# A change to a kernel

A Trainium2 kernel in Tile. Each change is traced through the code before it is run; then its result is given, and at the end why.

## The inputs

From the reference program:

~~~python
kernel_name = 'mk_recurrent_d1_jaxref_r4_5720d6'
~~~

The reference program's inputs, by name, type and shape:

~~~text
L0_attn_x: float32 [2, 2048, 256]
L0_attn_Ws: float32 [16, 256]
L0_attn_bs: float32 [16]
L0_attn_Wi: float32 [16, 256]
L0_attn_bi: float32 [16]
L0_attn_Wo: float32 [256, 16]
L0_attn_bo: float32 [256]
L0_attn_Wg: float32 [256, 256]
L0_attn_bg: float32 [256]
L0_attn_ln_w: float32 [256]
L0_attn_ln_b: float32 [256]
L0_attn_A: float32 [16, 16]
L0_ffn_input_ids: int32 [2, 128]
L0_ffn_gate_w: float32 [16, 256]
L0_ffn_gate_b: float32 [16]
L0_ffn_w13: float32 [16, 256, 256]
L0_ffn_w2: float32 [16, 256, 128]
L0_ffn_w13_s: float32 [256, 256]
L0_ffn_w2_s: float32 [256, 128]
~~~

## The kernel

This version passes the check below.

~~~python
from contextlib import ExitStack
import concourse.bass as bass
import concourse.tile as tile
from concourse import mybir
from concourse.masks import make_identity, make_upper_triangular
from concourse._compat import with_exitstack
F32 = mybir.dt.float32
F16 = mybir.dt.float16
I32 = mybir.dt.int32
U32 = mybir.dt.uint32
AF = mybir.ActivationFunctionType
ALU = mybir.AluOpType
AX = mybir.AxisListType
LN_EPS = 1e-5
TOPK = 4
ROUTE_SCALE = 2.5
WARM = (8, 1)
KEEP = 8
PACES = (0.5, 0.6, 0.55)
NPACE = (0.5, 0.9)
FPACE = (0.9, 0.8)
RPACE = (0.8, 0.4)
LATER = 2
SPACE = 0.5
RSQRT_GUESS = 1597463007.0
@with_exitstack
def kernel_body(
    ctx: ExitStack,
    tc: tile.TileContext,
    x: bass.AP,
    WsT: bass.AP,
    bs: bass.AP,
    WiT: bass.AP,
    bi: bass.AP,
    WoT: bass.AP,
    bo: bass.AP,
    WgT: bass.AP,
    bg: bass.AP,
    ln_w: bass.AP,
    ln_b: bass.AP,
    AT: bass.AP,
    gwT: bass.AP,
    gb: bass.AP,
    w13T: bass.AP,
    w2T: bass.AP,
    w13sT: bass.AP,
    w2sT: bass.AP,
    out: bass.AP,
):
    nc = tc.nc
    B, S, D = x.shape
    N = AT.shape[0]
    E = gwT.shape[1]
    I = w2T.shape[1]
    P = 128
    NC = D // P
    NG = 4
    J = B * S // (NG * P)
    L = 32
    LATE = 12
    CH = P * J // L
    T = 2 * P
    STARTS = (0, J, 20, 28)
    JT = [b - a for a, b in zip(STARTS, STARTS[1:] + (NG * J,))]
    RP = [jt * P for jt in JT]
    NT = [jt * TOPK + E for jt in JT]
    MT = [40, 56, 42, 24]
    PARTS = range(len(JT))
    JM, NM = max(JT), max(NT)
    FETCH = (7, 9, 0, 1)
    ONE = N
    assert B == 2 and NC == 2 and I == P and J == 8 and N == 16 and max(RP) <= 4096
    const = ctx.enter_context(tc.tile_pool(name="const", bufs=1))
    keep = ctx.enter_context(tc.tile_pool(name="keep", bufs=4))
    work = ctx.enter_context(tc.tile_pool(name="work", bufs=2))
    small = ctx.enter_context(tc.tile_pool(name="small", bufs=1))
    ps_gu = ctx.enter_context(tc.tile_pool(name="ps_gu", bufs=2, space=bass.MemoryType.PSUM))
    ps_y = ctx.enter_context(tc.tile_pool(name="ps_y", bufs=2, space=bass.MemoryType.PSUM))
    ps_t = ctx.enter_context(tc.tile_pool(name="ps_t", bufs=2, space=bass.MemoryType.PSUM))
    ps_r = ctx.enter_context(tc.tile_pool(name="ps_r", bufs=1, space=bass.MemoryType.PSUM))
    ps_b = ctx.enter_context(tc.tile_pool(name="ps_b", bufs=1, space=bass.MemoryType.PSUM))
    dram = ctx.enter_context(tc.tile_pool(name="dram", bufs=1, space=bass.MemoryType.DRAM))
    ctx.enter_context(tc.manual_schedule())
    def quarter(t, g):
        half = S // 2
        return t[g // 2, (g % 2) * half : (g % 2 + 1) * half, :].rearrange("(p j) d -> p j d", j=J)
    def place(g, j):
        i = g * J + j
        h = max(h for h in PARTS if STARTS[h] <= i)
        return h, i - STARTS[h]
    def within(g, j0, j1):
        while j0 < j1:
            h, at = place(g, j0)
            j2 = min(j1, j0 + JT[h] - at)
            yield h, at, j0, j2
            j0 = j2
    xs, ys, scattered = {}, {}, {}
    for h in PARTS:
        xs[h] = dram.tile([(NT[h] + E) * P, D], F32, tag=f"xs{h}", name=f"xs_{h}")
        ys[h] = dram.tile([NT[h] * P, D], F32, tag=f"ys{h}", name=f"ys_{h}")
        scattered[h] = []
    def pair_of(rows, t):
        return rows.rearrange("(t p) d -> p t d", p=P)[:, t : t + 2, :]
    def one_of(rows, t):
        return rows[t * P : (t + 1) * P, :]
    xn = {}
    def home(shape, name, *keys):
        at = PLACES[keys]
        return keep.tile(shape, F32, tag=f"big{at}", name=name, bufs=1)
    PLACES = {("xn", g): g for g in range(NG)}
    PLACES.update({("xnT", g): NG + g for g in range(NG)})
    PLACES.update({("gate", 0): 2 * NG, ("gate", 1): NG, ("gate", 2): NG + 1, ("gate", 3): NG + 2})
    PLACES.update({("oh", h): 2 * NG + 1 for h in PARTS})
    def load_x(g):
        xn[g] = home([P, J, D], f"xn_{g}", "xn", g)
        for j in range(0, J, 2):
            nc.sync.dma_start(out=xn[g][:, j : j + 2, :], in_=quarter(x, g)[:, j : j + 2, :])
    warm = const.tile([P, 1], F32, name="warm")
    nc.vector.memset(warm, 0.0)
    nc.scalar.activation(warm, warm, AF.Silu)
    load_x(0)
    gw = const.tile([P, NC, E], F32, name="gw")
    nc.scalar.dma_start(out=gw, in_=gwT.rearrange("(c p) e -> p c e", p=P))
    gbb = const.tile([P, E], F32, name="gbb")
    nc.scalar.dma_start(out=gbb, in_=gb.broadcast_to([P, E]))
    lnw = const.tile([P, NC, 1], F32, name="lnw")
    nc.scalar.dma_start(out=lnw, in_=ln_w.rearrange("(c p) o -> p c o", p=P))
    wsw = const.tile([P, NC, N], F32, name="wsw")
    nc.scalar.dma_start(out=wsw, in_=WsT.rearrange("(c p) n -> p c n", p=P))
    wiw = const.tile([P, NC, N], F32, name="wiw")
    nc.scalar.dma_start(out=wiw, in_=WiT.rearrange("(c p) n -> p c n", p=P))
    lnb = const.tile([P, NC, 1], F32, name="lnb")
    nc.scalar.dma_start(out=lnb, in_=ln_b.rearrange("(c p) o -> p c o", p=P))
    wg = const.tile([P, NC, D], F32, name="wg")
    nc.scalar.dma_start(out=wg, in_=WgT.rearrange("(c p) e -> p c e", p=P))
    brow = work.tile([1, D + 2 * N], F32, tag="yt", name="brow")
    nc.scalar.dma_start(out=brow[:, 0:D], in_=bg)
    nc.scalar.dma_start(out=brow[:, D : D + N], in_=bs)
    nc.scalar.dma_start(out=brow[:, D + N : D + 2 * N], in_=bi)
    gin = const.tile([P, NC, E + N], F32, name="gin")
    ident = const.tile([P, P], F32, name="ident")
    make_identity(nc, ident)
    ones = const.tile([P, P], F32, name="ones")
    nc.gpsimd.memset(ones, 1.0)
    iota_e = const.tile([P, E, JM], F16, name="iota_e")
    nc.gpsimd.iota(iota_e, pattern=[[1, E], [0, JM]], base=0, channel_multiplier=0,
                   allow_small_or_imprecise_dtypes=True)
    iota_p = const.tile([P, 1], F32, name="iota_p")
    nc.gpsimd.iota(iota_p, pattern=[[1, 1]], base=0, channel_multiplier=1,
                   allow_small_or_imprecise_dtypes=True)
    before = const.tile([P, P], F32, name="before")
    make_upper_triangular(nc, before, diag=False)
    going = {}
    for n in sorted(set(JT)):
        going[n] = const.tile([P, E, n], F16, name=f"going_{n}")
        nc.gpsimd.memset(going[n], 1.0)
        nc.gpsimd.memset(going[n][:, :, 0:1], 0.0)
    u_tok = const.tile([P, J, NG, 32], F32, name="u_tok")
    nc.gpsimd.memset(u_tok, 0.0)
    nc.gpsimd.memset(u_tok[:, :, :, ONE : ONE + 1], 40.0)
    a_bd = const.tile([P, P], F32, name="a_bd")
    nc.gpsimd.memset(a_bd, 0.0)
    h_in = const.tile([P, CH], F32, name="h_in")
    nc.gpsimd.memset(h_in, 0.0)
    tick = const.tile([1, 1], F32, name="tick")
    bcat = const.tile([P, D + N], F32, name="bcat")
    w13s = const.tile([P, NC, 2 * I], F32, name="w13s")
    w2s = const.tile([P, D], F32, name="w2s")
    w13 = const.tile([P, E, NC, 2 * I], F32, name="w13")
    w2 = const.tile([P, E, D], F32, name="w2")
    wob = const.tile([P, D], F32, name="wob")
    def load_shared():
        nc.sync.dma_start(out=w13s, in_=w13sT.rearrange("(c p) f -> p c f", p=P))
        nc.sync.dma_start(out=w2s, in_=w2sT)
    def load_experts():
        for e in range(0, E, 4):
            for c in range(NC):
                nc.sync.dma_start(
                    out=w13[:, e : e + 4, c, :],
                    in_=w13T[e : e + 4, c * P : (c + 1) * P, :].rearrange("e p f -> p e f"),
                )
            nc.sync.dma_start(
                out=w2[:, e : e + 4, :], in_=w2T[e : e + 4].rearrange("e p f -> p e f")
            )
    def load_others():
        for g in range(NG):
            nc.sync.dma_start(out=a_bd[32 * g : 32 * g + N, 32 * g : 32 * g + N], in_=AT)
            nc.sync.dma_start(out=wob[32 * g : 32 * g + N, :], in_=WoT)
            nc.sync.dma_start(out=wob[32 * g + ONE : 32 * g + ONE + 1, :], in_=bo)
    def input_weights():
        nc.vector.tensor_copy(gin[:, :, 0:E], gw)
        nc.vector.tensor_add(wsw, wsw, wiw)
        for c in range(NC):
            nc.vector.tensor_scalar_mul(gin[:, c, E : E + N], wsw[:, c, :], lnw[:, c, :])
    def weights():
        nc.vector.tensor_add(brow[:, D : D + N], brow[:, D : D + N], brow[:, D + N : D + 2 * N])
        lnb_r = work.tile([P, NC, P], F32, tag="yt", name="lnb_r")
        for c in range(NC):
            nc.scalar.activation(lnb_r[:, c, :], ones, AF.Copy, scale=lnb[:, c, :])
        yield 0.6
        pb = ps_t.tile([P, 512], F32, tag="xt", name="pb")
        for rhs, w, at in ((wg, D, 0), (wsw, N, D)):
            for c in range(NC):
                nc.tensor.matmul(
                    pb[:, at : at + w], lhsT=lnb_r[:, c, :], rhs=rhs[:, c, :],
                    start=(c == 0), stop=False,
                )
            nc.tensor.matmul(
                pb[:, at : at + w], lhsT=ones[0:1, :], rhs=brow[:, at : at + w],
                start=False, stop=True,
            )
        nc.scalar.copy(bcat, pb[:, 0 : D + N])
        for c in range(NC):
            nc.scalar.activation(wg[:, c, :], wg[:, c, :], AF.Copy, scale=lnw[:, c, :])
        yield 1.0
    gate, hhs, sc, rs2, xnT = {}, {}, {}, {}, {}
    def rsqrt(rs, v, h):
        bits = small.tile(list(v.shape), I32, tag="bits", name="bits")
        t = small.tile(list(v.shape), F32, tag="t", name="t")
        nc.vector.tensor_single_scalar(bits, v.bitcast(I32), 1, op=ALU.logical_shift_right)
        nc.vector.tensor_scalar_mul(h, v, -0.5)
        nc.vector.tensor_scalar(rs.bitcast(I32), bits, -1.0, RSQRT_GUESS, ALU.mult, ALU.add)
        for _ in range(3):
            yield 0.5
            nc.vector.tensor_mul(t, rs, rs)
            nc.vector.tensor_mul(t, t, h)
            nc.vector.scalar_tensor_tensor(rs, t, 1.5, rs, ALU.add, ALU.mult)
        yield 0.2
    def norms(segs, hurry=False):
        tiles = [(g, j) for g, j0, j1 in segs for j in range(j0, j1)]
        n, name = len(tiles), "_".join(f"{g}{j0}" for g, j0, _ in segs)
        st = small.tile([P, n, 6], F32, tag="st", name=f"st_{name}")
        mv = small.tile([P, n, 2], F32, tag="mv", name=f"mv_{name}")
        for i, (g, j) in enumerate(tiles):
            nc.vector.bn_stats(st[:, i, :], xn[g][:, j, :])
            nc.vector.bn_aggr(mv[:, i, :], st[:, i, :])
            if i % 2:
                yield 1.1
        v = small.tile([P, 2, n], F32, tag="v", name=f"v_{name}")
        h = small.tile([P, 2, n], F32, tag="h", name=f"h_{name}")
        rs = small.tile([P, 2, n], F32, tag="rs", name=f"rs_{name}", bufs=4)
        i = 0
        for g, j0, j1 in segs:
            rs2[g, j0, j1] = rs[:, 1, i : i + j1 - j0]
            for j in range(j0, j1):
                rs2[g, j] = rs[:, 1, i : i + 1]
                i += 1
        def second():
            nc.vector.reciprocal(v[:, 1, :], v[:, 0, :])
            nc.vector.tensor_mul(v[:, 1, :], v[:, 1, :], mv[:, :, 1])
            nc.vector.tensor_scalar_add(v[:, 1, :], v[:, 1, :], LN_EPS)
        nc.vector.tensor_scalar_add(v[:, 0, :], mv[:, :, 1], LN_EPS)
        if hurry:
            yield from rsqrt(rs[:, 0, :], v[:, 0, :], h[:, 0, :])
        else:
            second()
            yield from rsqrt(rs, v, h)
            shift = small.tile([P, n], F32, tag="shift", name=f"shift_{name}")
            nc.vector.scalar_tensor_tensor(
                shift, mv[:, :, 0], -1.0, rs[:, 0, :], ALU.mult, ALU.mult
            )
        for i, (g, j) in enumerate(tiles):
            if hurry or i % 2:
                nc.vector.tensor_scalar(
                    xn[g][:, j, :], xn[g][:, j, :], mv[:, i, 0:1], rs[:, 0, i : i + 1],
                    ALU.subtract, ALU.mult,
                )
            else:
                nc.scalar.activation(
                    xn[g][:, j, :], xn[g][:, j, :], AF.Identity,
                    bias=shift[:, i : i + 1], scale=rs[:, 0, i : i + 1],
                )
            if i % 2:
                yield 0.7
        if hurry:
            input_weights()
            second()
            yield from rsqrt(rs[:, 1, :], v[:, 1, :], h[:, 1, :])
    def turn_x(g, jj):
        pt = ps_t.tile([P, NC, T], F32, tag="xt", name=f"pt_{g}_{jj}")
        for c in range(NC):
            for b in range(2):
                nc.tensor.transpose(
                    pt[:, c, b * P : (b + 1) * P], xn[g][:, jj + b, c * P : (c + 1) * P], ident
                )
        nc.scalar.copy(xnT[g][:, jj // 2], pt)
    def scores_of(h, at, n):
        if h not in sc:
            sc[h] = small.tile([P, JT[h], E], F32, tag=f"sc{h}", name=f"sc_{h}")
        return sc[h][:, at : at + n, :]
    inputs_of = {}
    def front(g, j0=0, j1=J):
        pg = ps_b.tile([P, J, E + N], F32, tag="tab", name=f"pg_{g}_{j0}")
        if g not in xnT:
            xnT[g] = home([P, J // 2, NC, T], f"xnT_{g}", "xnT", g)
        turn_x(g, j0)
        yield 0.5
        if g == 0:
            for jj in range(j0, j1, 2):
                if jj + 2 < j1:
                    turn_x(g, jj + 2)
                    yield 0.5
                for b in range(2):
                    for c in range(NC):
                        nc.tensor.matmul(
                            pg[:, jj + b, :], lhsT=xnT[g][:, jj // 2, c, b * P : (b + 1) * P],
                            rhs=gin[:, c, :], start=(c == 0), stop=(c == NC - 1),
                        )
                yield 0.4
            got = pg.rearrange("p (q b) n -> p q b n", b=2)
        else:
            for jj in range(j0 + 2, j1, 2):
                turn_x(g, jj)
                yield 0.5
            W = E + N
            up = pg.rearrange("p j n -> p (j n)")
            for c in range(NC):
                for q in range(J // 2):
                    nc.tensor.matmul(
                        up[q * W : (q + 1) * W, :], lhsT=gin[:, c, :], rhs=xnT[g][:, q, c, :],
                        start=(c == 0), stop=(c == NC - 1),
                    )
            sT = work.tile([P, 2, P], F32, tag="hh", name=f"sT_{g}")
            nc.scalar.copy(sT, up.rearrange("p (b t) -> p b t", b=2))
            yield 1.0
            ps = ps_t.tile([P, 2, J // 2, W], F32, tag="xt", name=f"ps_{g}")
            for b in range(2):
                nc.tensor.transpose(ps[:, b].rearrange("p q n -> p (q n)"), sT[:, b, :], ident)
            got = ps.rearrange("p b q n -> p q b n")
        for h, at, a, b in within(g, j0, j1):
            nc.scalar.activation(
                scores_of(h, at, b - a).rearrange("p (q b) n -> p q b n", b=2),
                got[:, a // 2 : b // 2, :, 0:E], AF.Tanh, scale=0.5,
            )
        if g == 0:
            us = small.tile([P, J, N], F32, tag="us", name="us")
            nc.scalar.copy(us.rearrange("p (q b) n -> p q b n", b=2), got[:, :, :, E : E + N])
            inputs_of[0] = us.rearrange("p (q b) n -> p q b n", b=2)
        else:
            inputs_of[g] = got[:, :, :, E : E + N]
            inputs(g)
        yield 0.6
    def inputs(g):
        u = u_tok[:, :, g, 0:N]
        nc.vector.tensor_mul(
            u.rearrange("p (q b) n -> p q b n", b=2), inputs_of[g],
            rs2[g, 0, J].rearrange("p (q b) -> p q b", b=2).unsqueeze(3).broadcast_to([P, J // 2, 2, N]),
        )
        nc.vector.tensor_add(
            u, u, bcat[:, D : D + N].unsqueeze(1).broadcast_to([P, J, N])
        )
    def project(g, early=False, j0=0, j1=J):
        if g not in gate:
            gate[g] = home([P, J, D], f"gate_{g}", "gate", g)
            hhs[g] = keep.tile([P, J * P], F32, tag="hhs", name=f"hhs_{g}")
        xT = {j: xnT[g][:, j // 2] for j in range(j0, j1, 2)}
        for j in range(j0, j1, 2):
            for b in range(2):
                pc = ps_y.tile([P, 512], F32, tag="y", name=f"pc_{g}_{j}_{b}")
                for c in range(NC):
                    nc.tensor.matmul(
                        pc[:, 0:D], lhsT=xT[j][:, c, b * P : (b + 1) * P], rhs=wg[:, c, :],
                        start=(c == 0), stop=(c == NC - 1),
                    )
                if early:
                    nc.scalar.copy(gate[g][:, j + b, :], pc[:, 0:D])
                yield 0.9
                if not early:
                    biased(g, j + b, pc[:, 0:D])
            hh = hhs[g][:, j * P : (j + 2) * P]
            for i in range(2):
                gu = ps_gu.tile([P, 512], F32, tag="gu", name=f"gus_{g}_{j}_{i}")
                for c in range(NC):
                    nc.tensor.matmul(
                        gu[:, 0:T], lhsT=w13s[:, c, i * I : (i + 1) * I], rhs=xT[j][:, c, :],
                        start=(c == 0), stop=(c == NC - 1),
                    )
                if i == 0:
                    nc.scalar.activation(hh, gu[:, 0:T], AF.Silu)
                yield 0.9
            nc.vector.tensor_mul(hh, gu[:, 0:T], hh)
            if not early:
                opened(g, j)
            yield 0.8
    def biased(g, j, v):
        nc.vector.scalar_tensor_tensor(
            gate[g][:, j, :], v, rs2[g, j], bcat[:, 0:D], ALU.mult, ALU.add
        )
    def opened(g, j):
        nc.scalar.activation(
            gate[g][:, j : j + 2, :], gate[g][:, j : j + 2, :], AF.Tanh, scale=0.5
        )
    def late(g, j0, j1):
        for j in range(j0, j1, 2):
            for b in range(2):
                biased(g, j + b, gate[g][:, j + b, :])
            opened(g, j)
            yield 1.0
    wk, texp, rows_at, i8 = {}, {}, {}, {}
    odd = const.tile([1, len(JT) + 1], F32, name="odd")
    routed, placed = set(), set()
    iota_e1 = const.tile([P, E], F32, name="iota_e1")
    nc.gpsimd.iota(iota_e1, pattern=[[1, E]], base=0, channel_multiplier=0,
                   allow_small_or_imprecise_dtypes=True)
    own = const.tile([P, E], F32, name="own")
    nc.gpsimd.memset(own, 1.0)
    nc.gpsimd.affine_select(own, own, pattern=[[-P // E, E]], compare_op=ALU.is_ge, fill=0.0,
                            base=0, channel_multiplier=1)
    nc.gpsimd.affine_select(own, own, pattern=[[P // E, E]], compare_op=ALU.is_ge, fill=0.0,
                            base=P // E - 1, channel_multiplier=-1)
    eighth = {}
    for h in PARTS:
        eighth[h] = const.tile([P, 2], F32, name=f"eighth_{h}")
        nc.gpsimd.iota(eighth[h], pattern=[[1, 2]], base=NT[h] * P // 8, channel_multiplier=2,
                       allow_small_or_imprecise_dtypes=True)
    def apart(ins, group):
        tc.declare_no_dep(ins, group=group, reason="rows differ")
        tc.add_to_no_dep_group(group, ins)
        nc.gpsimd.memset(tick, 0.0)
    def fill_first():
        source = u_tok.rearrange("p j g n -> p (j g n)")
        n = source.shape[1] // D
        for rows, t0 in ((xs[0], 0), (ys[0], MT[0] // n * n)):
            for t in range(t0, NT[0], 2 * n):
                nc.sync.dma_start(
                    out=rows[t * P : (t + 2 * n) * P, :].rearrange(
                        "(q p t) d -> p q (t d)", p=P, t=n
                    ),
                    in_=source.unsqueeze(1).broadcast_to([P, 2, n * D]),
                )
    def fill_behind(h):
        for rows, t0 in ((xs[h], TOPK * JT[h]), (ys[h], MT[h])):
            for t in range(t0, NT[h], J):
                n = min(J, NT[h] - t)
                nc.sync.dma_start(
                    out=rows[t * P : (t + n) * P, :].rearrange("(t p) d -> p t d", p=P),
                    in_=xn[0][:, 0:n, :],
                )
    def fill(h, at8):
        for i in range(2):
            ins = nc.gpsimd.indirect_dma_start(
                out=xs[h].rearrange("(r e) d -> r (e d)", e=8), in_offset=None,
                out_offset=bass.IndirectOffsetOnAxis(ap=at8[:, i : i + 1], axis=0),
                in_=xn[0].rearrange("p j d -> p (j d)"),
            )
            apart(ins.ins, f"fill{h}")
    def best(g):
        for h, at, a, b in within(g, 0, J):
            n = b - a
            s = sc[h][:, at : at + n, :]
            if h not in i8:
                i8[h] = small.tile([P, JT[h], 8], U32, tag=f"i8{h}", name=f"i8_{h}")
            nc.vector.tensor_scalar(s, s, 0.5, 0.5, ALU.mult, ALU.add)
            bia = small.tile([P, J, E], F32, tag="bia", name=f"bia_{g}_{a}")
            m8 = small.tile([P, J, 8], F32, tag="m8", name=f"m8_{g}_{a}")
            nc.vector.tensor_add(bia[:, 0:n], s, gbb.unsqueeze(1).broadcast_to([P, n, E]))
            yield 0.4
            for j in range(0, n, 4):
                for jj in range(j, min(j + 4, n)):
                    nc.vector.max(m8[:, jj, :], bia[:, jj, :])
                for jj in range(j, min(j + 4, n)):
                    nc.vector.max_index(i8[h][:, at + jj, :], m8[:, jj, :], bia[:, jj, :])
                yield 1.0
    def route(h):
        s, jt, ntile = sc[h], JT[h], NT[h]
        f8 = small.tile([P, TOPK, jt], F16, tag="f8", name=f"f8_{h}")
        nc.vector.tensor_copy(f8, i8[h][:, :, 0:TOPK].rearrange("p j k -> p k j"))
        both = home([P, (TOPK * 3 + 3) * E * jt // 2], f"oh_{h}", "oh", h)
        tmp = both[:, 0 : TOPK * E * jt].rearrange("p (k e j) -> p k e j", k=TOPK, e=E)
        halves = both[:, TOPK * E * jt :].bitcast(F16).rearrange("p (k e j) -> p k e j", k=TOPK + 3, e=E)
        oh, half, mask = halves[:, 0:TOPK], halves[:, TOPK : TOPK + 2], halves[:, TOPK + 2]
        nc.vector.tensor_tensor(
            oh, f8.unsqueeze(2).broadcast_to([P, TOPK, E, jt]),
            iota_e[:, :, 0:jt].unsqueeze(1).broadcast_to([P, TOPK, E, jt]), ALU.is_equal,
        )
        yield 0.05 * jt
        nc.vector.tensor_add(half, oh[:, 0:2], oh[:, 2:4])
        nc.vector.tensor_add(mask, half[:, 0], half[:, 1])
        yield 0.05 * jt
        rows = small.tile([P, E], F32, tag="rows", name=f"rows_{h}")
        nc.vector.tensor_reduce(rows, mask, AX.X, ALU.add)
        pr = ps_t.tile([P, 512], F32, tag="xt", name=f"pr_{h}")
        nc.tensor.matmul(pr[:, 0:E], lhsT=before, rhs=rows, start=True, stop=True)
        nc.tensor.matmul(pr[:, E : 2 * E], lhsT=ones, rhs=rows, start=True, stop=True)
        pos = small.tile([P, E, jt], F32, tag="r1", name=f"pos_{h}")
        nc.vector.tensor_tensor_scan(
            pos.rearrange("p e j -> p (e j)"), going[jt].rearrange("p e j -> p (e j)"),
            mask.rearrange("p e j -> p (e j)"), 0.0, ALU.mult, ALU.add,
        )
        ci = small.tile([P, E], I32, tag="ci", name=f"ci_{h}")
        nc.vector.tensor_scalar_add(ci, pr[:, E : 2 * E], float(P - 1))
        nc.vector.tensor_single_scalar(ci, ci, P.bit_length() - 1, op=ALU.logical_shift_right)
        nt = small.tile([P, E], F32, tag="nt", name=f"nt_{h}")
        nc.vector.tensor_copy(nt, ci)
        end = small.tile([P, 1, E], F32, tag="end", name=f"end_{h}")
        nc.vector.tensor_tensor_scan(end[:, 0, :], ones[:, 0:E], nt, 0.0, ALU.mult, ALU.add)
        off = small.tile([P, E, 1], F32, tag="off", name=f"off_{h}")
        nc.vector.tensor_sub(off[:, :, 0], end[:, 0, :], nt)
        nc.vector.scalar_tensor_tensor(
            off[:, :, 0], off[:, :, 0], float(P), pr[:, 0:E], ALU.mult, ALU.add
        )
        nc.vector.scalar_tensor_tensor(
            pos, pos, -1.0, off.broadcast_to([P, E, jt]), ALU.add, ALU.add
        )
        yield 2.0
        tl = small.tile([P, E], F32, tag="tl", name=f"tl_{h}")
        nc.vector.scalar_tensor_tensor(
            tl, end[:, 0, :], -float(ntile + 1), iota_e1, ALU.add, ALU.subtract
        )
        nc.vector.scalar_tensor_tensor(tl, nt, 0.0, tl, ALU.is_gt, ALU.mult)
        nc.vector.tensor_mul(tl, tl, own)
        ll = small.tile([P, 1], F32, tag="ll", name=f"ll_{h}")
        nc.vector.tensor_reduce(ll, tl, AX.X, ALU.add)
        at8 = keep.tile([P, 2], I32, tag="at8", name=f"at8_{h}", bufs=3)
        nc.vector.scalar_tensor_tensor(
            at8, ll.broadcast_to([P, 2]), float(P // 8), eighth[h], ALU.mult, ALU.add
        )
        if h:
            fill(h, at8)
            send_rest(h - 1)
        nc.vector.tensor_mul(tmp, oh, pos.unsqueeze(1).broadcast_to([P, TOPK, E, jt]))
        yield 0.07 * jt
        sf = small.tile([P, jt * TOPK], F32, tag="sf", name=f"sf_{h}")
        nc.vector.tensor_reduce(
            sf.rearrange("p (j k) -> p j k", k=TOPK), tmp.rearrange("p k e j -> p j k e"),
            AX.X, ALU.add,
        )
        rows_at[h] = keep.tile([P, jt * TOPK], I32, tag="rows_at", name=f"rows_at_{h}", bufs=4)
        nc.vector.tensor_copy(rows_at[h], sf)
        placed.add(h)
        yield 0.1 * jt
        te = small.tile([P, E], F32, tag="te", name=f"te_{h}")
        nc.vector.tensor_tensor(te, iota_p.broadcast_to([P, E]), end[:, 0, :], ALU.is_ge)
        tf = small.tile([P, 1], F32, tag="tf", name=f"tf_{h}")
        nc.vector.tensor_reduce(tf, te, AX.X, ALU.add)
        pe = ps_t.tile([P, 512], F32, tag="xt", name=f"pe_{h}")
        nc.tensor.matmul(pe[0:1, 0:ntile], lhsT=tf, rhs=ident[:, 0:ntile], start=True, stop=True)
        texp[h] = keep.tile([1, ntile], I32, tag="texp", name=f"texp_{h}", bufs=4)
        nc.vector.tensor_scalar_min(texp[h], pe[0:1, 0:ntile], float(E - 1))
        nc.vector.tensor_scalar(
            odd[:, h : h + 1], end[0:1, 0, E - 1 : E], -float(MT[h]), 0.0, ALU.add, ALU.max
        )
        yield 1.0
        routed.add(h)
        wk[h] = keep.tile([P, jt, TOPK], F32, tag=f"wk{h}", name=f"wk_{h}", bufs=1)
        turned = small.tile([P, E, jt], F32, tag="r1", name=f"turned_{h}")
        nc.scalar.copy(turned, s.rearrange("p j e -> p e j"))
        nc.vector.tensor_mul(tmp, oh, turned.unsqueeze(1).broadcast_to([P, TOPK, E, jt]))
        yield 0.07 * jt
        nc.vector.tensor_reduce(wk[h], tmp.rearrange("p k e j -> p j k e"), AX.X, ALU.add)
        den = small.tile([P, jt], F32, tag="den", name=f"den_{h}")
        nc.vector.tensor_reduce(den, wk[h], AX.X, ALU.add)
        nc.vector.reciprocal(den, den)
        nc.vector.tensor_scalar_mul(den, den, ROUTE_SCALE)
        nc.vector.tensor_mul(wk[h], wk[h], den.unsqueeze(2).broadcast_to([P, jt, TOPK]))
        yield 0.07 * jt + 0.4
    U = u_tok.rearrange("p j g n -> p j (g n)")
    H = const.tile([P, J, P], F32, name="H")
    end1 = const.tile([P, CH], F32, name="end1")
    miss = const.tile([P, 1], F32, name="miss")
    odd_sum = const.tile([1, 1], F32, name="odd_sum")
    n_odd = const.tile([1, 1], I32, name="n_odd")
    per = P // CH
    def at(t, s):
        return t[:, s % J, s // J :: per]
    def run(first):
        for s in range(LATE if first else 0, L):
            if first and s == LATE:
                nc.scalar.activation(at(H, s), at(U, s), AF.Tanh)
                yield 1.0
                continue
            pr = ps_r.tile([P, CH], F32, tag="rec", name="pr")
            nc.tensor.matmul(
                pr, lhsT=a_bd, rhs=(h_in if s == 0 else at(H, s - 1)), start=True, stop=True
            )
            hs = small.tile([P, CH], F32, tag="hs", name="hs", bufs=2)
            nc.vector.tensor_add(hs, pr, at(U, s))
            nc.scalar.activation(at(H, s), hs, AF.Tanh)
            yield 1.0
    def hand_on():
        end = at(H, L - 1)
        nc.vector.tensor_copy(h_in[:, 1:CH], end[:, 0 : CH - 1])
        for g in (1, 3):
            nc.vector.tensor_copy(
                h_in[32 * g : 32 * (g + 1), 0:1], end[32 * (g - 1) : 32 * g, CH - 1 : CH]
            )
    def recurrence():
        for jj in range(0, J, 4):
            pu = ps_t.tile([P, 512], F32, tag="xt", name=f"pu_{jj}")
            for j in range(jj, jj + 4):
                nc.tensor.transpose(pu[:, (j - jj) * P : (j - jj + 1) * P], U[:, j, :], ident)
            nc.vector.tensor_copy(U[:, jj : jj + 4, :], pu.rearrange("p (j t) -> p j t", j=4))
            yield 1.0
        yield from run(True)
        hand_on()
        nc.vector.tensor_copy(end1, at(H, L - 1))
        yield 1.0
        yield from run(False)
        ne = small.tile([P, CH], F32, tag="ne", name="ne")
        nc.vector.tensor_tensor(ne, end1, at(H, L - 1), ALU.not_equal)
        nc.vector.tensor_reduce(miss, ne, AX.X, ALU.add)
        pn = ps_r.tile([P, CH], F32, tag="rec", name="pn")
        nc.tensor.matmul(pn[0:1, 0:1], lhsT=miss, rhs=ones[:, 0:1], start=True, stop=True)
        nc.vector.tensor_copy(odd[:, len(JT) :], pn[0:1, 0:1])
        yield 1.0
    PE = [mybir.EngineType.PE]
    AHEAD = 8
    pairs = [(h, t) for h in PARTS for t in range(0, MT[h], 2)]
    eid, xrow, xT, gus, hid, yrow = {}, {}, {}, {}, {}, {}
    ACT, DVE = [mybir.EngineType.Activation], [mybir.EngineType.DVE]
    def experts_of(numbers, engines=PE):
        _, got = nc.values_load_multi_w_load_instructions(
            numbers, engines=engines, min_val=0, max_val=E - 1,
            skip_runtime_bounds_check_because="a sum of comparisons, at most E - 1",
        )
        return got if isinstance(got, (list, tuple)) else [got]
    left = {}
    def send(h):
        left[h] = [(i, k) for i in range(JT[h]) for k in range(TOPK)]
        send_rest(h, 0 if h == len(JT) - 1 else KEEP)
    def send_rest(h, n=0):
        while len(left[h]) > n:
            i, k = left[h].pop(0)
            g, j = divmod(STARTS[h] + i, J)
            ins = nc.gpsimd.indirect_dma_start(
                out=xs[h], in_=xn[g][:, j, :], in_offset=None,
                out_offset=bass.IndirectOffsetOnAxis(
                    ap=rows_at[h][:, TOPK * i + k : TOPK * i + k + 1], axis=0
                ),
            )
            scattered[h].append(ins.ins)
            apart(ins.ins, f"scatter{h}")
    def fetch(h, i, k, rows):
        nc.gpsimd.indirect_dma_start(
            out=rows, out_offset=None, in_=ys[h],
            in_offset=bass.IndirectOffsetOnAxis(
                ap=rows_at[h][:, TOPK * i + k : TOPK * i + k + 1], axis=0
            ),
        )
    def after_all_sent(ins, h):
        for sins in scattered[h]:
            tc.add_manual_dep(
                ins.ins, sins.name,
                mybir.DependencyInfo(mybir.DependencyClass.Sync, mybir.DependencyReason.DATA),
                reason="all rows of the part are in their slots",
            )
    def load_pair(n):
        h, t = pairs[n]
        xrow[n] = work.tile([P, 2, D], F32, tag="xrow", name=f"xrow_{n}", bufs=3)
        ins = nc.sync.dma_start(
            out=xrow[n].rearrange("p i d -> p (i d)"), in_=pair_of(xs[h], t)
        )
        after_all_sent(ins, h)
    def store_pair(n):
        h, t = pairs[n]
        nc.sync.dma_start(
            out=pair_of(ys[h], t), in_=yrow[n].rearrange("p i d -> p (i d)")
        )
    def turn_in(n):
        pt = ps_t.tile([P, NC, 2, P], F32, tag="xt", name=f"xt_{n}")
        for c in range(NC):
            for i in range(2):
                nc.tensor.transpose(pt[:, c, i, :], xrow[n][:, i, c * P : (c + 1) * P], ident)
        xT[n] = work.tile([P, NC, 2, P], F32, tag="xT", name=f"xT_{n}")
        nc.scalar.copy(xT[n], pt)
    w1, of_copy = {}, {}
    def weights_a(n):
        weights_of(n, 0)
    def weights_b(n):
        weights_of(n, 1)
    def weights_of(n, i):
        h, t = pairs[n]
        if t % AHEAD == 0:
            m = min(AHEAD, MT[h] - t)
            got = experts_of(texp[h][0:1, t + i : t + m : 2], DVE if i and h < LATER else ACT)
            for j, e in enumerate(got):
                of_copy[h, t + 2 * j + i] = e
        w1[n, i] = work.tile([P, NC, 2 * I], F32, tag="w1", name=f"w1_{n}_{i}", bufs=3)
        own = w13[:, bass.ds(of_copy[h, t + i], 1), :, :].rearrange("p e c f -> p (e c f)")
        to = w1[n, i].rearrange("p c f -> p (c f)")
        if i and h < LATER:
            nc.vector.tensor_copy(to, own)
        else:
            nc.scalar.copy(to, own)
    def first(n):
        gus[n] = ps_gu.tile([P, 2, 2, P], F32, tag="gu", name=f"gu_{n}")
        first_of(n, 0)
    def first_of(n, i):
        for f in range(2):
            for c in range(NC):
                nc.tensor.matmul(
                    gus[n][:, f, i, :], lhsT=w1[n, i][:, c, f * I : (f + 1) * I],
                    rhs=xT[n][:, c, i, :], start=(c == 0), stop=(c == NC - 1),
                )
    def first_too(n):
        first_of(n, 1)
        hid[n] = work.tile([P, 2, P], F32, tag="hh", name=f"hh_{n}")
        nc.scalar.activation(hid[n], gus[n][:, 0], AF.Silu)
    def times(n):
        nc.vector.tensor_mul(hid[n], gus[n][:, 1], hid[n])
    def second(n):
        h, t = pairs[n]
        if t % AHEAD == 0:
            m = min(AHEAD, MT[h] - t)
            for i, e in enumerate(experts_of(texp[h][0:1, t : t + m])):
                eid[h, t + i] = e
        y = ps_y.tile([P, 2, D], F32, tag="y", name=f"y_{n}")
        for i in range(2):
            nc.tensor.matmul(
                y[:, i, :], lhsT=hid[n][:, i, :], rhs=w2[:, bass.ds(eid[h, t + i], 1), :],
                start=True, stop=True,
            )
        yrow[n] = work.tile([P, 2, D], F32, tag="yrow", name=f"yrow_{n}")
        nc.scalar.copy(yrow[n], y)
    def rest(h):
        for t in range(MT[h], NT[h]):
            e = experts_of(texp[h][0:1, t : t + 1])[0]
            xr = small.tile([P, D], F32, tag="r1", name=f"r_row_{h}_{t}")
            after_all_sent(nc.sync.dma_start(out=xr, in_=one_of(xs[h], t)), h)
            pt = ps_r.tile([P, NC, P], F32, tag="rec", name=f"r_xt_{h}_{t}")
            for c in range(NC):
                nc.tensor.transpose(pt[:, c, :], xr[:, c * P : (c + 1) * P], ident)
            xt = small.tile([P, NC, P], F32, tag="r2", name=f"r_t_{h}_{t}")
            nc.scalar.copy(xt, pt)
            gu = ps_r.tile([P, 2 * I], F32, tag="rec", name=f"r_gu_{h}_{t}")
            for c in range(NC):
                nc.tensor.matmul(
                    gu, lhsT=xt[:, c, :], rhs=w13[:, bass.ds(e, 1), c, :],
                    start=(c == 0), stop=(c == NC - 1),
                )
            hh = small.tile([P, D], F32, tag="r1", name=f"r_hh_{h}_{t}")
            nc.scalar.activation(hh[:, 0:I], gu[:, 0:I], AF.Silu)
            nc.vector.tensor_mul(hh[:, 0:I], gu[:, I : 2 * I], hh[:, 0:I])
            ph = ps_r.tile([P, P], F32, tag="rec", name=f"r_ph_{h}_{t}")
            nc.tensor.transpose(ph, hh[:, 0:I], ident)
            hT = small.tile([P, NC, P], F32, tag="r2", name=f"r_hT_{h}_{t}")
            nc.vector.tensor_copy(hT[:, 0, :], ph)
            y = ps_r.tile([P, D], F32, tag="rec", name=f"r_y_{h}_{t}")
            nc.tensor.matmul(
                y, lhsT=hT[:, 0, :], rhs=w2[:, bass.ds(e, 1), :], start=True, stop=True
            )
            yr = small.tile([P, D], F32, tag="r1", name=f"r_yr_{h}_{t}")
            nc.vector.tensor_copy(yr, y)
            nc.sync.dma_start(out=one_of(ys[h], t), in_=yr)
    def exceptions():
        nc.vector.tensor_reduce(odd_sum, odd, AX.X, ALU.add)
        nc.vector.tensor_copy(n_odd, odd_sum)
        yield 0.5
        r = nc.values_load(
            n_odd[0:1, 0:1], min_val=0, max_val=P * CH + sum(NT),
            skip_runtime_bounds_check_because="comparisons and tiles beyond the usual number",
        )
        with tc.If(r > 0):
            with tc.For_i(0, 2 * CH, 1):
                hand_on()
                all_of(run(False))
            for h in PARTS:
                rest(h)
        yield 1.0
    def gated(*gs):
        for j in range(0, J, 2):
            po = {
                g: (ps_b if g == gs[0] else ps_r).tile(
                    [P, 2, D], F32, tag="tab" if g == gs[0] else "rec", name=f"po_{g}_{j}"
                ) for g in gs
            }
            for b in range(2):
                for g in gs:
                    nc.tensor.matmul(
                        po[g][:, b, :], lhsT=H[32 * g : 32 * g + ONE + 1, j + b, :],
                        rhs=wob[32 * g : 32 * g + ONE + 1, :], start=True, stop=True,
                    )
            yield 0.9
            for g in gs:
                o = gate[g][:, j : j + 2, :]
                nc.vector.scalar_tensor_tensor(o, o, 1.0, po[g], ALU.add, ALU.mult)
                yield 0.6
                nc.vector.scalar_tensor_tensor(o, o, 0.5, xn[g][:, j : j + 2, :], ALU.mult, ALU.add)
                yield 0.6
    def tiles_of(h):
        return [divmod(i, J) for i in range(STARTS[h], STARTS[h] + JT[h], 2)]
    fetched = {}
    n_fetched = [0]
    def fetch_rows(h, n):
        at = FETCH[n_fetched[0] % len(FETCH)]
        n_fetched[0] += 1
        fetched[h, n] = keep.tile([P, 2, TOPK, D], F32, tag=f"big{at}", name=f"y4_{h}_{n}", bufs=1)
        for b in range(2):
            for k in range(TOPK):
                fetch(h, 2 * n + b, k, fetched[h, n][:, b, k, :])
    def finish(h):
        tiles = tiles_of(h)
        xr, yt = {}, {}
        DEPTH = len(FETCH)
        def load(n):
            if n < len(tiles):
                fetch_rows(h, n)
        def load_x2(n):
            g, j = tiles[n]
            xr[n] = work.tile([P, 2, D], F32, tag="xr", name=f"xr_{g}_{j}", bufs=3)
            nc.sync.dma_start(out=xr[n], in_=quarter(x, g)[:, j : j + 2, :])
        def last(n):
            g, j = tiles[n]
            nc.vector.tensor_mul(yt[n], gate[g][:, j : j + 2, :], yt[n])
            nc.vector.tensor_add(xr[n], yt[n], xr[n])
            nc.sync.dma_start(out=quarter(out, g)[:, j : j + 2, :], in_=xr[n])
        for n in range(2):
            load_x2(n)
        for n in range(DEPTH):
            load(n)
        yield 0.1
        for n, (g, j) in enumerate(tiles):
            yt[n] = work.tile([P, 2, D], F32, tag="yt", name=f"yt_{g}_{j}")
            py = ps_y.tile([P, 2, D], F32, tag="y", name=f"ysh_{g}_{j}")
            for b in range(2):
                nc.tensor.matmul(
                    py[:, b, :], lhsT=hhs[g][:, (j + b) * P : (j + b + 1) * P], rhs=w2s,
                    start=True, stop=True,
                )
            yield 0.9
            for b in range(2):
                for k in range(TOPK):
                    nc.vector.scalar_tensor_tensor(
                        yt[n][:, b, :], fetched[h, n][:, b, k, :], wk[h][:, 2 * n + b, k : k + 1],
                        py[:, b, :] if k == 0 else yt[n][:, b, :], ALU.mult, ALU.add,
                    )
                    if k % 2:
                        yield 1.0
            nc.scalar.activation(yt[n], yt[n], AF.Silu)
            yield 0.4
            load(n + DEPTH)
            if n > 0:
                last(n - 1)
                if n + 1 < len(tiles):
                    load_x2(n + 1)
            yield 1.2
        last(len(tiles) - 1)
        yield 1.2
    def chain(*parts):
        for part in parts:
            yield from part
    def in_turn(*parts):
        parts = list(parts)
        while parts:
            for part in list(parts):
                got = next(part, None)
                if got is None:
                    parts.remove(part)
                else:
                    yield got
    def all_of(part):
        for _ in part:
            pass
    LEAD = 2
    LAG = 3
    load_x(1)
    fill_first()
    load_x(2)
    load_x(3)
    load_shared()
    load_others()
    all_of(norms([(0, 0, J)], True))
    load_experts()
    for h in PARTS[1:]:
        fill_behind(h)
    def busy(n):
        pw = ps_gu.tile([P, 512], F32, tag="gu", name="pw")
        for _ in range(n):
            nc.tensor.matmul(
                pw, lhsT=ident, rhs=u_tok[:, 0:4, :, :].rearrange("p j g n -> p (j g n)"),
                start=True, stop=True,
            )
    busy(WARM[0])
    all_of(front(0))
    begin = weights()
    next(begin)
    early = project(0, True)
    sent = set()
    for n, _ in enumerate(chain(best(0), route(0))):
        if n == 0:
            all_of(begin)
            busy(WARM[1])
        if n > 5:
            next(early, None)
        if 0 in placed and 0 not in sent:
            sent.add(0)
            send(0)
    starts = [sum(MT[:h]) // 2 for h in PARTS]
    now = [0]
    done = {""}
    def mark(name):
        done.add(name)
        return
        yield
    def after(name, slot=0):
        while name not in done or now[0] < slot:
            yield None
    class Lane:
        def __init__(self, *parts):
            self.part, self.pace, self.credit, self.over = chain(*parts), 1.0, 0.0, False
        def gap(self):
            self.credit = min(self.credit + self.pace, 2.5)
            while self.credit > 0 and not self.over:
                got = next(self.part, "over")
                if got == "over":
                    self.over = True
                elif got is None:
                    break
                elif isinstance(got, tuple):
                    self.pace = got[0]
                else:
                    self.credit -= got
    def pace(v):
        yield (v,)
    def inputs_0():
        inputs(0)
        yield 0.5
    def rest_of(part):
        for _ in part:
            yield 0.9
    def sending(h):
        send(h)
        return
        yield
    norming = Lane(
        pace(NPACE[0]), norms([(1, 0, J)]), mark("n1"), norms([(2, 0, J)]), mark("n2"),
        after("1"), pace(NPACE[1]), norms([(3, 0, J)]), mark("n3"),
    )
    fronting = Lane(
        pace(FPACE[0]), after("n1"), front(1), mark("f1"), after("n2"), front(2), mark("f2"),
        after("n3"), front(3), mark("f3"),
    )
    routing = Lane(
        pace(RPACE[0]), after("f1"), best(1), after("f2"), best(2), route(1), sending(1), mark("1"),
        pace(RPACE[1]), after("f3"), best(3), inputs_0(), mark("u"), route(2), sending(2),
        route(3), sending(3), mark("2"), late(0, 0, J), mark("l0"),
    )
    filling = Lane(
        pace(PACES[0]), rest_of(early), after("f1"), project(1), mark("p1"), after("f2"), project(2),
        after("f3"), project(3), mark("p3"),
    )
    closing = Lane(
        pace(PACES[1]), after("p1"), after("rec"), after("l0"),
        exceptions(), gated(0, 1), pace(PACES[2]), finish(0), after("p3"), pace(PACES[1]), gated(2, 3), mark("gated"), pace(PACES[2]),
        after("", starts[2] + LAG + 1), finish(1), after("", starts[3] + LAG + 1), finish(2), mark("end"),
    )
    stepping = Lane(pace(SPACE), after("u"), recurrence(), mark("rec"))
    lanes = [norming, fronting, routing, filling, closing, stepping]
    def gaps(n):
        for _ in range(n):
            for lane in lanes:
                lane.gap()
    while 1 not in placed:
        gaps(1)
    for n in range(len(pairs) + LAG):
        now[0] = n
        while n + LEAD < len(pairs) and not scattered[pairs[n + LEAD][0]]:
            routing.gap()
        if 0 <= n - LAG:
            store_pair(n - LAG)
        for m in range(0 if n == 0 else n + LEAD, min(n + LEAD + 1, len(pairs))):
            load_pair(m)
        for stages in (
            ((turn_in, 0), (times, 2), (weights_a, 0)), ((first, 1),), ((weights_b, 0), (first_too, 1)), ((second, 2),)
        ):
            for stage, lag in stages:
                if 0 <= n - lag < len(pairs):
                    stage(n - lag)
            gaps(1)
    while not closing.over:
        now[0] += 1
        gaps(1)
    all_of(finish(len(JT) - 1))
_OUTS = [((2, 2048, 256), "float32")]
def kernel(**inputs):
    import numpy as _np
    import concourse.bacc as _bacc
    import concourse.tile as _tile
    from concourse import mybir as _mybir
    from concourse.bass_utils import run_bass_kernel_spmd as _run
    def arr(name):
        return _np.asarray(inputs[name])
    laid = {
        "x": arr("L0_attn_x"),
        "WsT": arr("L0_attn_Ws").T,
        "bs": arr("L0_attn_bs")[None, :],
        "WiT": arr("L0_attn_Wi").T,
        "bi": arr("L0_attn_bi")[None, :],
        "WoT": arr("L0_attn_Wo").T,
        "bo": arr("L0_attn_bo")[None, :],
        "WgT": arr("L0_attn_Wg").T,
        "bg": arr("L0_attn_bg")[None, :],
        "ln_w": arr("L0_attn_ln_w")[:, None],
        "ln_b": arr("L0_attn_ln_b")[:, None],
        "AT": arr("L0_attn_A").T,
        "gwT": arr("L0_ffn_gate_w").T,
        "gb": arr("L0_ffn_gate_b")[None, :],
        "w13T": arr("L0_ffn_w13").transpose(0, 2, 1),
        "w2T": arr("L0_ffn_w2").transpose(0, 2, 1),
        "w13sT": arr("L0_ffn_w13_s").T,
        "w2sT": arr("L0_ffn_w2_s").T,
    }
    nc = _bacc.Bacc("TRN2", target_bir_lowering=False, num_devices=1)
    arrays, args = {}, []
    for name, v in laid.items():
        a = _np.ascontiguousarray(v)
        arrays[f"in_{name}_dram"] = a
        args.append(nc.dram_tensor(f"in_{name}_dram", a.shape, _mybir.dt.from_np(a.dtype), kind="ExternalInput").ap())
    for i, (shape, dtype) in enumerate(_OUTS):
        dt = _mybir.dt.from_np(_np.dtype(dtype))
        args.append(nc.dram_tensor(f"out_{i}_dram", shape, dt, kind="ExternalOutput").ap())
    with _tile.TileContext(nc) as tc:
        kernel_body(tc, *args)
    r = _run(nc, [arrays], core_ids=[0])
    got = tuple(r.results[0][f"out_{i}_dram"] for i in range(len(_OUTS)))
    return got[0]
~~~

## The check

Each version is built for the chip and then run in the instruction-level simulator with its race detector on. The run must end, and the outputs must be finite and agree with the reference within bounds. A version can fail by a data race, a semaphore race, a deadlock, NaN or inf, wrong values, a read of memory that it has not written, or a refusal by the build. The simulator fills memory that was never written with NaN and refuses most reads of bytes that still belong to an earlier tile. Tile gives a tile its slot at its first write; tiles of one tag take their slots in the order in which the code first writes them, while other ready work may be reordered; a deadlock over slots is found when the kernel is built.

## Change 1, to the kernel above

~~~diff
--- before.py
+++ after.py
@@ -15,6 +15,7 @@
 TOPK = 4
 ROUTE_SCALE = 2.5
 WARM = (8, 1)
+OTHERS = (1, 1)
 KEEP = 8
 PACES = (0.5, 0.6, 0.55)
 NPACE = (0.5, 0.9)
@@ -288,7 +289,7 @@
         if h not in sc:
             sc[h] = small.tile([P, JT[h], E], F32, tag=f"sc{h}", name=f"sc_{h}")
         return sc[h][:, at : at + n, :]
-    inputs_of = {}
+    inputs_of, fronted = {}, set()
     def front(g, j0=0, j1=J):
         pg = ps_b.tile([P, J, E + N], F32, tag="tab", name=f"pg_{g}_{j0}")
         if g not in xnT:
@@ -339,6 +340,7 @@
         else:
             inputs_of[g] = got[:, :, :, E : E + N]
             inputs(g)
+        fronted.add(g)
         yield 0.6
     def inputs(g):
         u = u_tok[:, :, g, 0:N]
@@ -461,7 +463,8 @@
                 for jj in range(j, min(j + 4, n)):
                     nc.vector.max_index(i8[h][:, at + jj, :], m8[:, jj, :], bia[:, jj, :])
                 yield 1.0
-    def route(h):
+    sums_of = {}
+    def route(h, whole=True):
         s, jt, ntile = sc[h], JT[h], NT[h]
         f8 = small.tile([P, TOPK, jt], F16, tag="f8", name=f"f8_{h}")
         nc.vector.tensor_copy(f8, i8[h][:, :, 0:TOPK].rearrange("p j k -> p k j"))
@@ -542,6 +545,11 @@
         )
         yield 1.0
         routed.add(h)
+        sums_of[h] = tmp, oh
+        if whole:
+            yield from shares(h)
+    def shares(h):
+        s, jt, (tmp, oh) = sc[h], JT[h], sums_of[h]
         wk[h] = keep.tile([P, jt, TOPK], F32, tag=f"wk{h}", name=f"wk_{h}", bufs=1)
         turned = small.tile([P, E, jt], F32, tag="r1", name=f"turned_{h}")
         nc.scalar.copy(turned, s.rearrange("p j e -> p e j"))
@@ -853,11 +861,11 @@
             pass
     LEAD = 2
     LAG = 3
+    load_shared()
     load_x(1)
     fill_first()
     load_x(2)
     load_x(3)
-    load_shared()
     load_others()
     all_of(norms([(0, 0, J)], True))
     load_experts()
@@ -875,16 +883,23 @@
     begin = weights()
     next(begin)
     early = project(0, True)
-    sent = set()
-    for n, _ in enumerate(chain(best(0), route(0))):
+    for n, _ in enumerate(chain(best(0), route(0, False))):
         if n == 0:
             all_of(begin)
             busy(WARM[1])
         if n > 5:
             next(early, None)
-        if 0 in placed and 0 not in sent:
-            sent.add(0)
-            send(0)
+    send(0)
+    def when_fronted(g):
+        while g not in fronted:
+            yield None
+    others = chain(early, when_fronted(1), project(1, True))
+    for n, _ in enumerate(chain(
+        norms([(1, 0, J), (2, 0, J)]), front(1), front(2), best(1), best(2), route(1, False),
+    )):
+        for _ in range(OTHERS[n > 20]):
+            next(others, None)
+    send(1)
     starts = [sum(MT[:h]) // 2 for h in PARTS]
     now = [0]
     done = {""}
@@ -916,28 +931,20 @@
         inputs(0)
         yield 0.5
     def rest_of(part):
-        for _ in part:
-            yield 0.9
+        for got in part:
+            yield got and 0.9
     def sending(h):
         send(h)
         return
         yield
-    norming = Lane(
-        pace(NPACE[0]), norms([(1, 0, J)]), mark("n1"), norms([(2, 0, J)]), mark("n2"),
-        after("1"), pace(NPACE[1]), norms([(3, 0, J)]), mark("n3"),
-    )
-    fronting = Lane(
-        pace(FPACE[0]), after("n1"), front(1), mark("f1"), after("n2"), front(2), mark("f2"),
-        after("n3"), front(3), mark("f3"),
-    )
+    norming = Lane(pace(NPACE[0]), norms([(3, 0, J)]), mark("n3"))
+    fronting = Lane(pace(FPACE[0]), after("n3"), front(3), mark("f3"))
     routing = Lane(
-        pace(RPACE[0]), after("f1"), best(1), after("f2"), best(2), route(1), sending(1), mark("1"),
-        pace(RPACE[1]), after("f3"), best(3), inputs_0(), mark("u"), route(2), sending(2),
-        route(3), sending(3), mark("2"), late(0, 0, J), mark("l0"),
+        pace(RPACE[0]), shares(0), shares(1), inputs_0(), after("f3"), best(3), mark("u"), route(2), sending(2),
+        route(3), sending(3), mark("2"), late(0, 0, J), late(1, 0, J), mark("l0"),
     )
     filling = Lane(
-        pace(PACES[0]), rest_of(early), after("f1"), project(1), mark("p1"), after("f2"), project(2),
-        after("f3"), project(3), mark("p3"),
+        pace(PACES[0]), rest_of(others), mark("p1"), project(2), after("f3"), project(3), mark("p3"),
     )
     closing = Lane(
         pace(PACES[1]), after("p1"), after("rec"), after("l0"),
@@ -950,8 +957,6 @@
         for _ in range(n):
             for lane in lanes:
                 lane.gap()
-    while 1 not in placed:
-        gaps(1)
     for n in range(len(pairs) + LAG):
         now[0] = n
         while n + LEAD < len(pairs) and not scattered[pairs[n + LEAD][0]]:
~~~

### Trace

1. The diff, hunk by hunk.
- `OTHERS = (1, 1)`: a pacing constant.
- `fronted`: a Python set, filled at the end of `front(g)`; no buffer.
- `route(h, whole)` is cut after `routed.add(h)`. The tail becomes `shares(h)`; it touches `tmp` and `oh` (views of `oh_{h}`, tag `big9`), `turned_{h}` (tag `r1`), `wk{h}`, `den`, `sc[h]`.
- `load_shared()` moves ahead of `load_x(1)` on the sync queue: `w13s`, `w2s`.
- Prologue: `route(0, False)`, `send(0)`, then `norms([(1,0,8),(2,0,8)])`, `front(1)`, `front(2)`, `best(1)`, `best(2)`, `route(1, False)`, interleaved with `others`; then `send(1)`. Tags `st`, `mv`, `v`, `h`, `rs`, `shift`, `big4` to `big6`, `big9`, `r1`, PSUM `xt`, `tab`, `y`, `gu`.
- `rest_of` passes `None` through.
- Lanes: `shares(0)`, `shares(1)`, `inputs_0()` open `routing`; `late(1, 0, J)` is added; the loop `while 1 not in placed` is removed.

2. Constants. `STARTS = (0, 8, 20, 28)`, so `JT = [8, 12, 8, 4]`. `up[q * W : (q + 1) * W, :]` with four `q` over 128 partitions gives W = 32 and E = 16. `PLACES[("oh", h)] = 2 * NG + 1 = 9` for every h, and `home` allocates with `bufs=1`. All four `oh_{h}` tiles share one slot. The pool `small` has `bufs=1`, so tag `r1` also has one slot.

3. `load_shared()` first. Both DMAs are plain loads into const tiles, read by `project` and `finish` as before. The tile dependencies order them, and only issue order moves.

4. The joint `norms`. n = 16. `rs2[1, 0, 8] = rs[:, 1, 0:8]`, taken at i = 0; the inner loop takes i to 8; `rs2[2, 0, 8] = rs[:, 1, 8:16]`. Both keys that `inputs(g)` asks for exist, and `rsqrt(rs, v, h)` writes both planes before `front(1)`. Tag `rs` has `bufs=4` and now three tiles (`rs_00`, `rs_10_20`, `rs_30`), so a slot is always free. Growth per partition: `st` 192 to 384 B, `mv`, `v`, `h`, `bits`, `t` 64 B more each, `rs` 4 × 64 B more, `shift` 32 B more, about 0.8 KiB. That is small, and the sum is skipped.

5. Counting the interleave. Is `gate_1` written before its slot is free, or read before it is written?
- First chain: `best(0)` yields 3 times, `route(0, False)` 6 times, so n = 0..8. `n > 5` gives 3 steps of `early`, which has 4 × 5 = 20. Seventeen remain.
- Second chain: `norms` 8 + 4 + 8 = 20 yields (n = 0..19), `front(1)` 6 (n = 20..25), `front(2)` 6, `best(1)` 3, `best(2)` 2 + 2, `route(1, False)` 6. The total is 45, n = 0..44.
- `early` ends at n = 16. `when_fronted(1)` yields `None` for n = 17..24. `fronted.add(1)` precedes the yield at n = 25, so `project(1, True)` runs its 20 steps at n = 25..44.
- `gate_1` takes `big4`, held by `xnT_0`, whose last readers are the matmuls of `early`, all traced by n = 16. `xnT[1]` is complete at n = 25.
- `gate_2` takes `big5` from `xnT_1` in `project(2)`, behind `rest_of(others)`.
Both hand-overs follow the last reader in code order.

6. `late(1, 0, J)`. With `early` true, `gate[1]` holds the raw copy `nc.scalar.copy(gate[g][:, j + b, :], pc[:, 0:D])`. `late(1)` applies `biased` and `opened` before `mark("l0")`, and `closing` has `after("l0")` ahead of `gated(0, 1)`. `rs_10_20` is still live then, within its four slots.

7. `send` and `inputs_0`. `send(0)` sets `left[0]` and leaves `KEEP = 8` scatters; `route(1)` calls `send_rest(0)` after `fill(1, at8)`. `send(1)` follows `rows_at[1]`. The removed loop only paced tracing until `1 in placed`, which the prologue now reaches itself. `mark("u")` still comes after `inputs_0()` and `after("f3")`, so all four groups of `u_tok` are written before `recurrence()`.

8. The slot `big9`. Accesses in code order after the change:
- `route(0, False)`: `nc.vector.tensor_tensor(oh, f8..., ALU.is_equal)` first writes `oh_0`, which takes the slot.
- `sums_of[0] = tmp, oh` keeps the views; `shares(0)` is not run.
- `route(1, False)`: `both = home(..., "oh_1", "oh", 1)`, and the same `is_equal` first writes `oh_1`. It needs the single slot.
- Main loop, first `gaps(1)`: `routing` starts `shares(0)`, with `nc.vector.tensor_mul(tmp, oh, turned...)` and `nc.vector.tensor_reduce(wk[h], tmp...)` on `oh_0`.
Is `oh_0` released before `oh_1` is first written? A tile's release depends on all its accessors, and these include the two instructions of `shares(0)`. In the passing version they stood inside `route(0)`, ahead of `route(1)`. Now the write of `oh_1` must wait for instructions traced after it. The Trainium skill, "PSUM — Partial Sum Buffer", states that the VectorE queue is strict FIFO. If code order is kept on VectorE, the `is_equal` of part 1 blocks the instructions it needs.

9. Could the scheduler lift `shares(0)` above `route(1)` and break the cycle? The tag `r1` decides. First writes in code order are `pos_0`, `pos_1`, `turned_0`, and tiles of one tag are first written in that order.
- `turned_0` (`nc.scalar.copy(turned, s...)`) comes after `pos_1` is written and, with one slot, released.
- `pos_1` is written by `tensor_tensor_scan(pos..., going[jt]..., mask...)`, where `mask = halves[:, TOPK + 2]` lies in `oh_1`.
- `oh_1` needs `big9`, so it needs the release of `oh_0`.
- `oh_0` is released only after `tensor_mul(tmp, oh, turned...)` of `shares(0)`, which reads `turned_0`.
The chain returns to `turned_0`. No ordering of ready work satisfies it, so the cycle holds on every schedule.

10. Remaining places. `shares(1)` runs before `route(2)` in `routing`, so the hand-over from `oh_1` to `oh_2` is in order. `route(2)` and `route(3)` keep `whole=True`. The fetched tiles on `big9` come in `finish(0)`, after `mark("l0")` and so after `route(3)`. `sc[0]` and `sc[1]` have their own tags and survive until `shares`. In PSUM, `ps_{g}` on `xt` is read by `inputs(g)` inside `front`; `project` uses only `y` and `gu`, and each tile's reader is traced before the tile two places later is written. `got and 0.9` returns `None` or 0.9, both handled by `Lane.gap`. `OTHERS[n > 20]` indexes with a bool and gives 1. No new operand crosses an engine or memory rule.

11. Weighing. The Python trace should finish without error, and the space growth of step 4 is an unlikely cause of refusal. The cycle of steps 8 and 9, over `big9` and `r1`, is certain, and a deadlock over slots is found when the kernel is built, before any simulation. A stale read of `oh_0` by `shares(0)` would need the slot to be handed on early, which the release rule excludes. The forecast is a deadlock reported at build, at the first write of `oh_1` in `route(1, False)`.

Verdict before the run: it deadlocks (chance of passing: 3 in 100).

### Result

The version deadlocked.

~~~text
DeadlockException: Deadlock detected!
Tile oh_1_859 (needed by I-860, InstTensorTensor from kernel.py::475) is waiting for a slot of tag 'big9' of pool 'keep' (bufs=1); all of that tag's slots are held by oh_0_396.
If the tiles on a line above must be live at the same time, raise bufs= for their tag or give some of them another tag.
  line 1017, in kernel: with _tile.TileContext(nc) as tc:
~~~

## Trying a fix

Steps 8 and 9 found this fault: `oh_1_859` waits at I-860, the `is_equal` on line 475, for the one slot of `big9` held by `oh_0_396`, which `shares(0)` still needs. The repair can let both tiles live together; `big7` is idle until `front(3)`, so `oh_0` can go there.

~~~diff
--- before.py
+++ after.py
@@ -112,5 +112,5 @@
     PLACES.update({("xnT", g): NG + g for g in range(NG)})
     PLACES.update({("gate", 0): 2 * NG, ("gate", 1): NG, ("gate", 2): NG + 1, ("gate", 3): NG + 2})
-    PLACES.update({("oh", h): 2 * NG + 1 for h in PARTS})
+    PLACES.update({("oh", h): 2 * NG + (1 if h else -1) for h in PARTS})
     def load_x(g):
         xn[g] = home([P, J, D], f"xn_{g}", "xn", g)
~~~

`oh_1` finds `big9` empty, while `oh_0` needs 3840 of the 8192 bytes of `big7`, so space does not grow. The new risk is the hand-over to `xnT_3`: `shares(0)` costs about 1.5 credits at pace 0.8, whereas `norms` of group 3 takes about 18 gaps first. `shares(1)` precedes `route(2)`, and `route(2)` sends the last rows of part 1 near gap 23, before their loads near gap 72. A hidden second fault stays possible but looks unlikely. Chance of passing: 87 in 100.

The patched version passed the check.

The run confirms that the build and the simulation complete with `oh_0` on `big7`; the patched version was not run on a chip. For the check the patch cures the fault: both tiles are live together and `shares(0)` stays deferred. It gives up some freedom, since `xnT_3` now also waits for `oh_0`. Tracing `shares(0)` ahead of `route(1, False)` would be another place to mend. The gap counts were not measured.

## Why change 1 failed

The rule comes from the tile release and the code: a tile holds its slot until its last traced accessor has run, and on a one-slot tag the next tile's first write waits for that. Before the change, `route(0)` ended with the accesses that are now in `shares(0)`, so all accesses of the first tile were traced ahead of `route(1)`, and one place for every part was enough.

On a chip. The build stops while the instructions are being ordered, so no program exists and nothing reaches a chip.

The trace in hindsight. Step 8 decided it: it found the single slot and the accessors of `oh_0` traced after the first write of `oh_1`. Step 9 closed the escape by reordering through `r1`. The message does not mention that tag; the patched version leaves `r1` as it was and breaks the cycle at `big9`. Step 4 skipped the space sum; the patched version keeps the joint `norms`, and its pass settles that the growth fits. The pass also supports the hand-overs of `big4` and `big5` in step 5 and `late(1, 0, J)` in step 6.

To carry over. When accesses to a tile are deferred, list the tiles of its tag in code order. With `bufs=n`, check that the deferred accesses are traced before the first write of the tile n places later (here n is 1, so the next tile), or give one of the tiles a slot that is idle for that long. On a one-slot tag, an access traced later than that write is safe only if it can still be ordered ahead of it, which step 9 ruled out here.
